# A change to a kernel

A Trainium2 kernel in raw Bass. Each change is traced through the code before it is run; then its result is given, and at the end why.

## The inputs

The reference program's inputs, by name, type and shape:

~~~text
x: float32 [6250, 512]
src: int32 [106250]
dst: int32 [106250]
edge_type_4: int32 [106250]
L0_gnn_self_W: float32 [512, 512]
L0_gnn_self_b: float32 [512]
L0_gnn_rel_W: float32 [4, 512, 512]
L0_gnn_rel_b: float32 [4, 512]
L0_gnn_ln1_w: float32 [512]
L0_gnn_ln1_b: float32 [512]
L0_gnn_W1: float32 [512, 1024]
L0_gnn_b1: float32 [1024]
L0_gnn_W2: float32 [1024, 512]
L0_gnn_b2: float32 [512]
L0_gnn_ln2_w: float32 [512]
L0_gnn_ln2_b: float32 [512]
L1_gnn_W_f: float32 [512, 4, 64]
L1_gnn_att_src_f: float32 [4, 64]
L1_gnn_att_dst_f: float32 [4, 64]
L1_gnn_bias_f: float32 [256]
L1_gnn_W_b: float32 [512, 4, 64]
L1_gnn_att_src_b: float32 [4, 64]
L1_gnn_att_dst_b: float32 [4, 64]
L1_gnn_bias_b: float32 [256]
L1_gnn_W_fuse: float32 [512, 512]
L1_gnn_b_fuse: float32 [512]
L1_gnn_bn_gamma: float32 [512]
L1_gnn_bn_beta: float32 [512]
~~~

## The kernel

This version passes the check below. Parts that the changes do not touch are left out, as marked.

~~~python
from contextlib import ExitStack
import concourse.bass as bass
from concourse import mybir
ALU = mybir.AluOpType
ACT = mybir.ActivationFunctionType
F32 = mybir.dt.float32
BF16 = mybir.dt.bfloat16
I32 = mybir.dt.int32
AX = mybir.AxisListType
P = 128
N = 6250
E = 106250
D = 512
R = 4
KD = D // P
# ... lines 16 to 19 left out
NB = (N + P - 1) // P
NPAD = NB * P
LAST = N - (NB - 1) * P
EC = 832
SG = 2
SE = SG * P
NG = (E + NB * (SE - 1)) // SE
NTILE = NG * SG
# ... lines 28 to 36 left out
TYPE_BITS = 2
LOCAL_BITS = 7
OTHER_BITS = 13
NODE_MASK = (1 << OTHER_BITS) - 1
KEY_AT = TYPE_BITS + OTHER_BITS
BASE = 3 << 28
LAST_KEY = 1.9999998807907104
PAD_NODE = NPAD - 1
COLS = 1024
TROWS = COLS // P
NTILE_UP = (NTILE + TROWS - 1) // TROWS * TROWS
NG_UP = NTILE_UP // SG
BT = 4
# ... lines 50 to 57 stand in the diff
    with eng.Fori(0, rounds) as j:
# ... lines 59 to 67 stand in the diff
def reused(k, ring):
    return not isinstance(k, int) or k >= ring
def program(nc, a):
    x, out = a["x"], a["out"]
    with ExitStack() as whole:
# ... lines 73 to 78 left out
        place_rows = [dram(f"place_rows{d}", (P * COLS + P, 1)) for d in range(2)]
        local_rows = [dram(f"local_rows{d}", (P * COLS, 1), BF16) for d in range(2)]
        fresh_rows = [dram(f"fresh_rows{d}", (P * COLS, 1)) for d in range(2)]
        names = set()
        def sems(ctx, text):
            got = []
            for n in text.split():
                assert n not in names, n
                names.add(n)
                got.append(ctx.enter_context(nc.semaphore(n)))
            return got
        def sb(ctx, name, shape, dt=F32):
            return ctx.enter_context(nc.sbuf_tensor(name, shape, dt))
# ... lines 92 to 99 stand in the diff
        group_block = sb(whole, "group_block", [P, 2, NG_UP], I32)
        recs = sb(whole, "recs", [P, 2, NTILE_UP])
# ... lines 102 to 113 stand in the diff
                    sort_and_project(nc, a, dict(locals()))
# ... lines 115 to 121 stand in the diff
                gat_edges(nc, a, dict(locals()))
            fuse(nc, a, dict(locals()))
def sort_units():
    first, second = [], []
    for d, to in ((0, first), (1, second)):
# ... lines 127 to 141 left out
def sort_plan(first_step, slot_us):
    cost = {0: 1.5, 1: 1.9, 2: 1.5}
    slots, ends, left, at = {}, [], slot_us[1], (first_step, 1)
    for n, (d, kind, q) in enumerate(sort_units()):
        for m, (stride, how) in enumerate(unit_stages(kind, q)):
            while left < cost[how] / 2:
                at = (at[0], at[1] + 1) if at[1] < R else (at[0] + 1, 0)
                left += slot_us[at[1]]
            slots.setdefault(at, []).append((n, m))
            left -= cost[how]
        ends.append(at)
# ... lines 153 to 159 stand in the diff
    with ExitStack() as ctx:
        w = room[:, 0:KD * W5].rearrange("p (k f) -> p k f", k=KD)
        bias = room[:, KD * W5:(KD + 1) * W5]
# ... lines 163 to 169 stand in the diff
        key_block = room[:, at:at + 2 * EC].rearrange("p (d c) -> p d c", d=2)
        signs = room[:, at + 2 * EC:at + 3 * EC]
        half_past = sb(ctx, "half_past", [P, NB])
# ... lines 173 to 175 left out
        missing_int = sb(ctx, "missing_int", [P, NB], I32)
# ... lines 177 to 181 left out
        xin = sb(ctx, "xinA", [P, 2, D])
        stats = sb(ctx, "statsA", [P, 2, 6])
        mv = sb(ctx, "mvA", [P, 2, 2])
        sd = sb(ctx, "sdA", [P, 2])
        rstd = sb(ctx, "rstdA", [P, 2])
        shift = sb(ctx, "shiftA", [P, 2])
# ... lines 188 to 192 left out
        (s_const, s_edge, s_bias, s_chain, s_key, s_half, s_above, s_counts, s_totals, s_padded,
         s_sort0, s_sort1, s_turned, s_back) = sems(
            ctx, "a_const a_edge a_bias a_chain a_key a_half a_above a_counts a_totals a_padded "
                 "a_sort0 a_sort1 a_turned a_back")
        (s_x0, s_x1, s_stats, s_mv, s_sd, s_rstd, s_shift, s_h, s_t, s_hT, s_o, s_copied, s_self,
         s_rel0, s_rel1, s_out0, s_out1) = sems(
            ctx, "a_x0 a_x1 a_stats a_mv a_sd a_rstd a_shift a_h a_t a_hT a_o a_copied a_self "
                 "a_rel0 a_rel1 a_out0 a_out1")
        s_w = sems(ctx, " ".join(f"a_w{i}" for i in range(R + 1)))
# ... lines 202 to 209 stand in the diff
        ops = {0: 2, 1: 4, 2: 2}
        done, held = {}, {}
        total, buf, latest = [0, 0], [1, 1], [None, None]
        before = {}
        for n, (d, kind, q) in enumerate(units):
            before[n], latest[d] = latest[d], n
            for m, (stride, how) in enumerate(unit_stages(kind, q)):
# ... lines 217 to 228 left out
        def _(pool):
            G = nc.gpsimd
            G.memset(ident[:], 0.0).then_inc(s_const, 1)
            G.memset(ones[:], 1.0).then_inc(s_const, 1)
            G.iota(row_int[:], [[P, 2]], base=0, channel_multiplier=1).then_inc(s_const, 1)
            pool.wait_ge(s_const, 3)
            G.affine_select(out=ident[:], in_=ident[:], compare_op=ALU.not_equal, fill=1.0, base=0,
                            pattern=[[-1, P]], channel_multiplier=1).then_inc(s_const, 1)
            G.iota(iota_row[:], [[1, P]], base=0, channel_multiplier=0,
                   allow_small_or_imprecise_dtypes=True).then_inc(s_const, 1)
# ... lines 239 to 255 stand in the diff
                             a["L0_gnn_rel_W"][r].rearrange("(k p) f -> p k f", p=P)).then_inc(s_w[r], 16)
            sp.dma_start(w[:, :, R * D:], a["L0_gnn_self_W"].rearrange("(k p) f -> p k f", p=P)).then_inc(s_w[R], 16)
            sp.dma_start(bias[:, 0:R * D], a["L0_gnn_rel_b"].rearrange("r f -> (r f)").partition_broadcast(P)).then_inc(s_bias, 16)
            sp.dma_start(bias[:, R * D:], a["L0_gnn_self_b"].partition_broadcast(P)).then_inc(s_bias, 16)
# ... lines 260 to 265 left out
        def _(dve):
            V = nc.vector
            chain = [0]
            def link(ins):
                chain[0] += 1
                ins.then_inc(s_chain, 1)
                dve.wait_ge(s_chain, chain[0])
            V.memset(eps_col[:], LN_EPS)
            for d in range(2):
# ... lines 275 to 280 stand in the diff
                V.tensor_copy(key_block[:, d, :], key_int).then_inc(s_key, 1)
                dve.wait_ge(s_key, d + 1)
            for d in range(2):
                link(V.tensor_scalar(key_int, edge[:, 1 - d], KEY_AT, BASE, ALU.logical_shift_left, ALU.bitwise_or))
                link(V.scalar_tensor_tensor(low, edge[:, d], float(R), edge[:, 2], ALU.mult, ALU.add))
                link(V.tensor_tensor(runs[:, d, 0, 0:EC].bitcast(I32), key_int, low, ALU.bitwise_or))
            link(V.tensor_scalar(pad_key[:], pad_key[:], KEY_AT + LOCAL_BITS, BASE, ALU.logical_shift_left, ALU.bitwise_or))
# ... lines 288 to 294 left out
            def count(d):
                dve.wait_ge(s_above, (d + 1) * NB)
                link(V.tensor_tensor(counts[:, d], above[:, d, 0:NB], above[:, d, 1:NB + 1], ALU.subtract))
                V.tensor_scalar(counts[:, d], counts[:, d], 0.5, None, ALU.mult).then_inc(s_counts, 1)
# ... lines 299 to 311 left out
            def stage(n, m):
# ... lines 313 to 317 left out
                if m == 0 and before[n] is not None:
                    dve.wait_ge(s_back, 2 * (before[n] + 1))
                elif m > 0:
                    dve.wait_ge(s_sort[d], done[n, m])
                if how == 1:
                    x = come.rearrange("p (m par two s) -> p m par two s", par=2, two=2, s=stride)
                    y = go.rearrange("p (m par two s) -> p m par two s", par=2, two=2, s=stride)
                    for par in range(2):
                        turned, kept = x[:, :, par, 1 - par, :], x[:, :, par, par, :]
                        V.scalar_tensor_tensor(y[:, :, par, 0, :], turned, -1.0, kept, ALU.mult, ALU.min).then_inc(s_sort[d], 1)
                        V.scalar_tensor_tensor(y[:, :, par, 1, :], turned, -1.0, kept, ALU.mult, ALU.max).then_inc(s_sort[d], 1)
# ... lines 329 to 331 left out
                if how == 2:
                    V.scalar_tensor_tensor(y[:, :, 0, :], x[:, :, 1, :], -1.0, x[:, :, 0, :], ALU.mult, ALU.min).then_inc(s_sort[d], 1)
                    V.scalar_tensor_tensor(y[:, :, 1, :], x[:, :, 1, :], -1.0, x[:, :, 0, :], ALU.mult, ALU.max).then_inc(s_sort[d], 1)
# ... lines 335 to 337 left out
            def tables(d):
                dve.wait_ge(s_back, 2 * (latest[d] + 1))
                bits = recs[:, d].bitcast(I32)
                if d == 0:
                    unpack(V, link, bits[:, 0:NTILE], scratch[:, 0:NTILE], flag[:, 0:NTILE], rel_idx[:], True, 0, local[:])
# ... lines 343 to 354 stand in the diff
                if 2 <= q < NB:
                    dve.wait_ge(s_rel_out[u], 8 * (q - u))
                    dve.wait_ge(s_base_out[u], 8 * (q - u))
                for i in range(R + 1):
                    if 0 <= q < NB:
# ... lines 360 to 378 stand in the diff
                        if i == 0 and k == FIRST[d]:
                            pad(d)
                    for n, m in slots.get((k, i), []):
                        stage(n, m)
            for d in range(2):
                tables(d)
        @block.scalar
        def _(act):
# ... lines 387 to 389 left out
            def count(some):
                for n in range(counted[0], min(counted[0] + some, 2 * NB)):
                    d, b = n // NB, n % NB
                    act.wait_ge(s_key, d + 1)
                    if n:
                        act.wait_ge(s_above, n)
                    S.activation(signs, key_block[:, d], ACT.Sign, bias=half_past[:, b:b + 1],
                                 accum_out=above[:, d, b + 1:b + 2]).then_inc(s_above, 1)
                counted[0] = min(counted[0] + some, 2 * NB)
            def back(n):
                d = units[n][0]
                act.wait_ge(s_turned, n + 1)
                if n == latest[d]:
                    for i in range(2):
                        S.copy(recs[:, d].rearrange("c (p j) -> c j p", j=TROWS)[:, 4 * i:4 * i + 4],
                               p_turn[:, i * 512:(i + 1) * 512].rearrange("c (j p) -> c j p", p=P)[:, :, 0:NTILE_UP // TROWS]).then_inc(s_back, 1)
# ... lines 406 to 412 stand in the diff
                    act.wait_ge(s_mv, k + 1)
                    S.activation(sd[:, u:u + 1], mv[:, u, 1:2], ACT.Sqrt, bias=eps_col[:]).then_inc(s_sd, 1)
                    act.wait_ge(s_shift, k + 1)
                    if k >= 2:
# ... lines 417 to 423 stand in the diff
                    act.wait_ge(s_t, k + 1)
# ... lines 425 to 430 stand in the diff
                    act.dma_start(g["rel_rows"].rearrange("(n r) f -> n (r f)", r=R)[q * P:(q + 1) * P],
                                  o[:, u, 0:R * D]).then_inc(s_rel_out[u], 16)
                    act.wait_ge(s_copied, q * (R + 1) + (R + 1))
                    act.dma_start(g["base_rows"][q * P:(q + 1) * P], o[:, u, R * D:]).then_inc(s_base_out[u], 16)
        @block.tensor
        def _(pe):
            T = nc.tensor
            def totals(d):
                pe.wait_ge(s_counts, d + 1)
                T.matmul(p_turn[:, d * 64:d * 64 + NB], ones[:], counts[:, d], start=True, stop=True).then_inc(s_totals, 1)
# ... lines 441 to 451 left out
            pe.wait_ge(s_const, NCONST)
            for k in range(NB + 2):
                u = k % 2
                if k < NB:
                    pe.wait_ge(s_h, k + 1)
# ... lines 457 to 482 left out
def unpack(V, link, recs, scratch, flag, idx, by_type, first, local):
    link(V.tensor_scalar(scratch, recs, KEY_AT, P - 1, ALU.logical_shift_right, ALU.bitwise_and))
    link(V.tensor_copy(local, scratch))
    link(V.tensor_scalar(scratch, recs, TYPE_BITS, NODE_MASK, ALU.logical_shift_right, ALU.bitwise_and))
    link(V.tensor_scalar(flag, scratch, float(N) - 0.5, float(P), ALU.is_ge, ALU.mult))
    link(V.tensor_tensor(local, local, flag, ALU.add))
    if by_type:
        link(V.tensor_scalar(idx, recs, NODE_MASK * R + R - 1, None, ALU.bitwise_and))
        link(V.tensor_scalar(idx, idx, float(NPAD * R - 1), None, ALU.min))
    else:
        link(V.tensor_scalar(idx, scratch, float(NPAD - 1), float(first), ALU.min, ALU.add))
def relational_edges(nc, a, g):
    acc, group_block = g["acc"], g["group_block"]
    ones, iota_row = g["ones"], g["iota_row"]
    sb, ps, sems = g["sb"], g["ps"], g["sems"]
    RING, RP = 4, 2
    W1 = D + 1
    with ExitStack() as ctx:
        rel_idx, local = g["rel_idx"], g["local"]
        stage = sb(ctx, "stageB", [P, RING, SG], I32)
# ... lines 503 to 520 stand in the diff
            sp.dma_start(g["w2"][:], a["L0_gnn_W2"].rearrange("(k p) f -> p k f", p=P)).then_inc(g["s_node_w"], 16)
            for d, t in enumerate("fb"):
                sp.dma_start(g["wg"][:, :, d * H * C:(d + 1) * H * C],
                             a["L1_gnn_W_" + t].rearrange("(k p) h c -> p k (h c)", p=P)).then_inc(g["s_node_w"], 16)
            def flat(rows, first):
                return rows[first:first + P * COLS].rearrange("(p c) o -> p (c o)", p=P)
            sp.wait_ge(s_sentinel, 1)
# ... lines 528 to 541 stand in the diff
            def step(k, u, r):
# ... lines 543 to 548 stand in the diff
            def step(k, u, r):
                pool.wait_ge(s_stage, k + 1)
                pool.nop(nofuse=True)
                if reused(k, RING):
                    pool.wait_ge(s_sum, k - (RING - 1))
                    pool.nop(nofuse=True)
                for j in range(SG):
                    nc.gpsimd.indirect_dma_start(
                        out=rows[u][j][:], out_offset=None, in_=g["rel_rows"],
                        in_offset=bass.IndirectOffsetOnAxis(ap=stage[:, u, j:j + 1], axis=0)).then_inc(s_rows[u], 16)
            run_steps(pool, NG, RING, 0, step)
        @block.vector
# ... lines 561 to 597 stand in the diff
                if live(k, NG):
                    if reused(k, RP):
                        dve.wait_ge(s_sum, k - 1)
                    for j in range(SG):
                        V.tensor_scalar(hot[:, u % RP, j], iota_row[:], local[:, bass.ds(k * SG + j, 1)], None,
# ... lines 603 to 613 stand in the diff
            def step(k, u, r):
                v = u % RP
                pe.wait_ge(s_hot, k * SG + SG)
                if reused(k, RP):
                    pe.wait_ge(s_add, k)
                pe.wait_ge(s_rows[u], r * (16 * SG) + 16 * SG)
                for j in range(SG):
                    T.matmul(p_sum[:, v, 0:D], hot[:, v, j], rows[u][j][:], start=(j == 0), stop=(j == SG - 1))
                    m = T.matmul(p_sum[:, v, D:W1], hot[:, v, j], ones[:, 0:1], start=(j == 0), stop=(j == SG - 1))
                m.then_inc(s_sum, 1)
            run_steps(pe, NG, RING, 0, step)
def relational_nodes(nc, a, g):
    acc, ident, eps_col = g["acc"], g["ident"], g["eps_col"]
    sb, ps, sems = g["sb"], g["ps"], g["sems"]
    W1C = D + 1
    W16 = 4 * H
    RING = 4
    with ExitStack() as ctx:
# ... lines 632 to 635 left out
        xin = sb(ctx, "xinC", [P, RING, D])
# ... lines 637 to 645 left out
        stats = sb(ctx, "statsC", [P, 3, 6])
        mv = sb(ctx, "mvC", [P, 3, 2])
        sd = sb(ctx, "sdC", [P, 3])
        rstd = sb(ctx, "rstdC", [P, 3])
        shift = sb(ctx, "shiftC", [P, 3])
# ... lines 651 to 656 left out
        s_w, s_set, s_wa, s_chain = sems(ctx, "c_w c_set c_wa c_chain")
# ... lines 658 to 667 left out
        def _(sp):
# ... lines 669 to 675 left out
            def step(k, u, r):
                if reused(k, RING):
                    sp.wait_ge(s_z, k - (RING - 1))
                sp.dma_start(xin[:, u], x_rows(a["x"], k)).then_inc(s_in[u], 16)
                sp.dma_start(y[:, u], x_rows(g["base_rows"], k)).then_inc(s_in[u], 16)
            run_steps(sp, NB, RING, 0, step)
        @block.vector
        def _(dve):
            V = nc.vector
            chain = [0]
            def link(ins):
                chain[0] += 1
                ins.then_inc(s_chain, 1)
                dve.wait_ge(s_chain, chain[0])
# ... lines 690 to 706 left out
            def norm(src, i, k, s_mv, s_sd, own, first):
                own(V.bn_stats(stats[:, i], src), k, first)
                dve.nop(nofuse=True)
                V.bn_aggr(mv[:, i], stats[:, i]).then_inc(s_mv, 1)
                dve.wait_ge(s_sd, k + 1)
                own(V.reciprocal(rstd[:, i:i + 1], sd[:, i:i + 1]), k, first + 1)
                own(V.scalar_tensor_tensor(shift[:, i:i + 1], mv[:, i, 0:1], -1.0, rstd[:, i:i + 1],
                                           ALU.mult, ALU.mult), k, first + 2)
            def step(k, u, r):
# ... lines 716 to 756 left out
        def _(act):
# ... lines 758 to 760 left out
            def step(k, u, r):
# ... lines 762 to 814 left out
        def _(pe):
# ... lines 816 to 819 left out
            def step(k, u, r):
# ... lines 821 to 865 left out
            run_steps(pe, NB, RING, 2, step)
def gat_scores(nc, a, g):
# ... lines 868 to 876 stand in the diff
        block = ctx.enter_context(nc.Block())
        @block.sync
        def _(sp):
            for d in range(2):
                firsts = g["place_rows"][d][1:1 + NBATCH * BE].rearrange("(k e) o -> o k e", e=BE)[:, :, 0]
                sp.dma_start(g["first"][d * H:(d + 1) * H], firsts.broadcast_to([H, NBATCH]),
                             allow_slow_non_contiguous=True).then_inc(s_first, 16)
        @block.gpsimd
        def _(pool):
            nc.gpsimd.memset(parts[:], 0.0).then_inc(s_zero, 1)
        @block.vector
        def _(dve):
            V = nc.vector
            chain = [0]
            def link(ins):
                chain[0] += 1
                ins.then_inc(s_chain, 1)
                dve.wait_ge(s_chain, chain[0])
            dve.wait_ge(s_zero, 1)
            link(V.tensor_copy(rest[:], aD[:]))
            for i in range(PARTS):
                for d in range(2):
# ... lines 899 to 912 stand in the diff
    sb, ps, sems = g["sb"], g["ps"], g["sems"]
    RING, R2 = 5, 2
    UNROLL = RING * R2
# ... lines 916 to 923 left out
    with ExitStack() as ctx:
        stage = sb(ctx, "stageE", [P, RING, TB], I32)
        rows = [sb(ctx, f"rowsE{i}", [P, TB, ROW]) for i in range(RING)]
        place = sb(ctx, "placeE", [P, R2, 2 * BE], BF16)
# ... lines 928 to 945 left out
        (s_stage, s_hotT, s_hot, s_e, s_scaled, s_leaky, s_ahead, s_top, s_diff, s_drop, s_kept, s_carried, s_change, s_c,
         s_factor, s_w, s_weight, s_local, s_msg, s_msg_act, s_sum, s_add, s_set) = sems(
            ctx, "e_stage e_hotT e_hot e_e e_scaled e_leaky e_ahead e_top e_diff e_drop e_kept e_carried e_change e_c "
                 "e_factor e_w e_weight e_local e_msg e_msg_act e_sum e_add e_set")
        s_rows = sems(ctx, " ".join(f"e_rows{i}" for i in range(RING)))
        s_place, s_fresh = sems(ctx, "e_place0 e_place1"), sems(ctx, "e_fresh0 e_fresh1")
        block = ctx.enter_context(nc.Block())
        @block.gpsimd
        def _(pool):
            def step(k, u, r):
                u5 = u % RING
                pool.wait_ge(s_stage, k + 1)
                pool.nop(nofuse=True)
                for n, i in enumerate(ORDER):
                    if reused(k, RING):
                        pool.wait_ge(s_sum, (k - RING) * GB + (n + 1))
                        pool.nop(nofuse=True)
                    for t in range(i * SG, i * SG + SG):
# ... lines 964 to 970 stand in the diff
                v = u % R2
                if reused(k, R2):
                    sp.wait_ge(s_hotT, k - 1)
                    sp.nop(nofuse=True)
                for d in range(2):
                    sp.dma_start(place[:, v, d * BE:(d + 1) * BE],
                                 g["local_rows"][d][bass.ds(k * BE, BE)].rearrange("e o -> (o e)").partition_broadcast(P)).then_inc(s_place[v], 16)
                if reused(k, R2):
                    sp.wait_ge(s_top, k - 1)
                    sp.nop(nofuse=True)
# ... lines 981 to 987 stand in the diff
            AHEAD = 3
            def copy_index(k, u, r):
                if reused(k, RING):
                    act.wait_ge(s_rows[u % RING], r * (UNROLL // RING * 16 * TB) + u // RING * (16 * TB))
                S.copy(stage[:, u % RING].rearrange("p (d j) -> p d j", d=2), idx[:, :, bass.ds(k * BT, BT)]).then_inc(s_stage, 1)
            def step(k, u, r):
                if live(k, NBATCH):
                    copy_index(k, u, r)
                if live(k - AHEAD, NBATCH):
                    q, v = k - AHEAD, (u - AHEAD) % R2
                    act.wait_ge(s_e, q + 1)
                    if reused(q, 1):
                        act.wait_ge(s_leaky, q)
                    S.mul(scaled[:], p_e[0:H2, v], SLOPE).then_inc(s_scaled, 1)
                if live(k - AHEAD - 1, NBATCH):
                    q, v, w = k - AHEAD - 1, (u - AHEAD - 1) % R2, (u - AHEAD - 1) % RING
                    act.wait_ge(s_w, q + 1)
                    if reused(q, R2):
                        act.wait_ge(s_msg, q - 1)
                        act.wait_ge(s_msg_act, (q - 1) * (BT * H))
                    S.activation(p_weight, p_w, ACT.Exp).then_inc(s_local, 1)
                    S.activation(weight[:, v].rearrange("p j c -> p (j c)"), p_w, ACT.Exp).then_inc(s_weight, 1)
                    S.copy(p_local.rearrange("p (d j) -> p d j", d=2), local[:, :, bass.ds(q * BT, BT)]).then_inc(s_local, 1)
                    act.wait_ge(s_weight, q + 1)
                    act.nop(nofuse=True)
                    for j in range(BT):
                        for h in range(H):
                            at = rows[w][:, BT + j, h * HW:(h + 1) * HW]
                            S.activation(at, at, ACT.Copy, scale=weight[:, v, j, H + h:H + h + 1]).then_inc(s_msg_act, 1)
                if live(k - AHEAD, NBATCH):
                    q, v = k - AHEAD, (u - AHEAD) % R2
                    act.wait_ge(s_drop, q + 1)
# ... lines 1020 to 1026 stand in the diff
            V.memset(top[:], NEVER).then_inc(s_set, 1)
            PIECE = (2 * NB * TW + PIECES - 1) // PIECES
            dve.wait_ge(s_set, 1)
            eye = ident[0:H2, 0:H2]
            def make_hotT(k, u, r):
                v = u % R2
                dve.wait_ge(s_place[v], r * (UNROLL // R2 * 32) + u // R2 * 32 + 32)
                if reused(k, R2):
                    dve.wait_ge(s_e, k - 1)
                V.tensor_scalar(hotT[:, v], place[:, v], part_col[:], None, ALU.is_equal).then_inc(s_hotT, 1)
# ... lines 1037 to 1039 left out
            def gather_sums(f, v, blocks):
                n0 = PIECES
                for n, i in enumerate(ORDER):
                    d, b = i // 2, blocks[n]
                    dve.wait_ge(s_sum, f * GB + (n + 1))
                    if i % 2 == 0:
                        if n == 0:
                            dve.wait_ge(s_add, f * EACH + PIECES)
                            dve.wait_ge(s_factor, f + 1)
                        for h in range(H):
                            at = acc[:, bass.ds(b * TW + h * HW, HW)]
                            V.scalar_tensor_tensor(at, at, factor[:, v, d * H + h:d * H + h + 1], p_s[:, i, h * HW:(h + 1) * HW],
                                                   ALU.mult, ALU.add).then_inc(s_add, 1)
# ... lines 1053 to 1056 left out
            def step(k, u, r):
# ... lines 1058 to 1067 left out
                if live(k - 1, NBATCH):
# ... lines 1069 to 1080 left out
                    V.tensor_tensor_scan(top[:, v][:, ::-1], fresh[:, v, 1:BE + 1][:, ::-1], p_ahead[0:H2, 0:BE][:, ::-1], NEVER,
                                         ALU.add, ALU.max).then_inc(s_top, 1)
# ... lines 1083 to 1085 left out
                    if reused(q, R2):
                        dve.wait_ge(s_w, q - 1)
                    V.tensor_tensor(e[:, v], p_e[0:H2, v], top[:, v], ALU.subtract).then_inc(s_diff, 1)
                if live(k - 2, NBATCH):
# ... lines 1090 to 1092 left out
                    dve.wait_ge(s_local, 2 * q + 2)
                    V.tensor_tensor(hot[:, v], iota_row[:].unsqueeze(1).broadcast_to([P, TB, P]),
                                    p_local.unsqueeze(2).broadcast_to([P, TB, P]), ALU.is_equal).then_inc(s_hot, 1)
                if live(k - 3, NBATCH):
                    blocks = [block_of(k - 3, 0), block_of(k - 3, 1)]
                if live(k - 2, NBATCH):
                    q, v, w = k - 2, u % R2, (u - 2) % RING
                    at = rows[w][:, 0:BT, 0:TW].rearrange("p j (h c) -> p j h c", h=H)
                    V.tensor_tensor(at, at, p_weight.rearrange("p (j c) -> p j c", j=BT)[:, :, 0:H].unsqueeze(3).broadcast_to([P, BT, H, HW]), ALU.mult).then_inc(s_msg, 1)
                if live(k - 3, NBATCH):
                    blocks += [block_of(k - 3, 2), block_of(k - 3, 3)]
                if live(k - 2, NBATCH):
                    q, v = k - 2, u % R2
                    dve.wait_ge(s_c, q + 1)
                    if reused(q, R2):
                        dve.wait_ge(s_add, (q - 1) * EACH + PIECES)
# ... lines 1109 to 1115 stand in the diff
            def block_of(q, n):
                return pe.value_load(group_block[0:1, n % 2, bass.ds(q * 2 + n // 2, 1)], min_val=0, max_val=2 * NB - 1)
            def step(k, u, r):
                blocks = []
                if live(k - 3, NBATCH):
# ... lines 1121 to 1123 left out
                for n, i in enumerate(ORDER):
                    if live(k - 3, NBATCH):
# ... lines 1126 to 1129 left out
                        if reused(q, 1):
                            pe.wait_ge(s_add, (q - 1) * EACH + n0 + ADDS[n])
# ... lines 1132 to 1137 left out
                if live(k, NBATCH):
# ... lines 1139 to 1147 left out
                    pe.wait_ge(s_rows[u5], r * (UNROLL // RING * 16 * TB) + u // RING * (16 * TB) + 16 * TB)
# ... lines 1149 to 1153 left out
                if live(k - 1, NBATCH):
# ... lines 1155 to 1160 left out
                    pe.wait_ge(s_diff, q + 1)
                    pe.nop(nofuse=True)
                    for j in range(BT):
# ... lines 1164 to 1170 stand in the diff
    HC = H * C
    GB = 4
    GN = GB * P
    NFULL = (NB + GB - 1) // GB
    RING = 5
    sides = acc[:, 0:2 * NB * TW].rearrange("p (d w) -> p d w", d=2)
    heads = acc[:, 0:2 * NB * TW].rearrange("p (d j c) -> p d j c", d=2, c=HW)
    groups = [range(i * GB, min((i + 1) * GB, NB)) for i in range(NFULL)]
    with ExitStack() as ctx:
# ... lines 1180 to 1185 left out
        stats = sb(ctx, "statsF", [P, KD, NFULL, 6])
        mv = sb(ctx, "mvF", [P, KD, 2])
        scale = sb(ctx, "scaleF", [P, KD])
        shift = sb(ctx, "shiftF", [P, KD])
# ... lines 1190 to 1192 left out
        (s_vec, s_w, s_vecT, s_cols, s_inv, s_comb, s_t, s_combT, s_f, s_fused, s_stats, s_mv, s_sd,
         s_chain, s_scale, s_shift, s_z, s_zT, s_y) = sems(
            ctx, "f_vec f_w f_vecT f_cols f_inv f_comb f_t f_combT f_f f_fused f_stats f_mv f_sd "
                 "f_chain f_scale f_shift f_z f_zT f_y")
        s_mid = sems(ctx, " ".join(f"f_mid{i}" for i in range(RING)))
# ... lines 1198 to 1222 left out
            def link(ins):
                chain[0] += 1
                ins.then_inc(s_chain, 1)
                dve.wait_ge(s_chain, chain[0])
# ... lines 1227 to 1338 left out
    for name, fill in (("src", NPAD), ("dst", NPAD), ("edge_type_4", 0)):
# ... lines 1340 to 1353 left out
~~~

## The check

Each version is built for the chip and then run in the instruction-level simulator with its race detector on. The run must end, and the outputs must be finite and agree with the reference within bounds. A version can fail by a data race, a semaphore race, a deadlock, NaN or inf, wrong values, a read of memory that it has not written, or a refusal by the build. The simulator fills memory that was never written with NaN and refuses most reads of bytes that still belong to an earlier tile.

## Change 1, to the kernel above

~~~diff
--- before.py
+++ after.py
@@ -50,8 +50,8 @@
 BE = BT * P
 NBATCH = NTILE_UP // BT
 NEVER = -3.0e38
-def run_steps(eng, total, unroll, lag, step):
-    lead = 1 + (lag + unroll - 1) // unroll
+def run_steps(eng, total, unroll, lag, step, least=0):
+    lead = max(least, 1 + (lag + unroll - 1) // unroll)
     for k in range(lead * unroll):
         step(k, k % unroll, k // unroll)
     rounds = total // unroll - lead
@@ -59,9 +59,6 @@
         for u in range(unroll):
             step(j * unroll + (lead * unroll + u), u, j + lead)
     for k in range(unroll * (rounds + lead), total + lag):
-        step(k, k % unroll, k // unroll)
-def all_steps(total, unroll, lag, step):
-    for k in range(total + lag):
         step(k, k % unroll, k // unroll)
 def live(k, total):
     return not isinstance(k, int) or 0 <= k < total
@@ -92,8 +89,6 @@
         def ps(ctx, name, shape, dt=F32):
             return ctx.enter_context(nc.psum_tensor(name, shape, dt))
         ident = sb(whole, "ident", [P, P])
-        ones = sb(whole, "ones", [P, P])
-        ones_last = sb(whole, "ones_last", [P, P])
         iota_row = sb(whole, "iota_row", [P, P])
         part_col = sb(whole, "part_col", [P, 1])
         eps_col = sb(whole, "eps_col", [P, 1])
@@ -102,12 +97,15 @@
         aD = sb(whole, "aD", [P, 2, NB, H])
         with ExitStack() as sums:
             acc = sb(sums, "acc", [P, NB * 2 * TW])
+            node_room = sb(sums, "node_room", [P, COLS])
+            node_local = node_room[:].bitcast(BF16)[:, 0:2 * NTILE_UP].rearrange("p (d c) -> p d c", d=2)
             with ExitStack() as layer0:
                 w1 = sb(layer0, "w1C", [P, KD, FF])
                 w2 = sb(layer0, "w2C", [P, KF, D])
                 wg = sb(layer0, "wgC", [P, KD, D])
                 (s_node_w,) = sems(layer0, "node_w")
                 with ExitStack() as tables:
+                    ones = sb(tables, "ones", [P, P])
                     rel_idx = sb(tables, "rel_idx", [P, NTILE], I32)
                     local = sb(tables, "local0", [P, NTILE])
                     in_order = sb(tables, "in_order", [P, 2, COLS])
@@ -115,7 +113,6 @@
                     relational_edges(nc, a, dict(locals()))
                 relational_nodes(nc, a, dict(locals()))
             with ExitStack() as attention:
-                local = sb(attention, "local", [P, 2, NTILE_UP])
                 parts = sb(attention, "parts", [P, 2, NB, PARTS, 2 * H], BF16)
                 first = sb(attention, "first", [2 * H, NBATCH])
                 gat_scores(nc, a, dict(locals()))
@@ -153,7 +150,7 @@
     return slots, ends
 def sort_and_project(nc, a, g):
     ident, ones, iota_row, eps_col = g["ident"], g["ones"], g["iota_row"], g["eps_col"]
-    ones_last, group_block, part_col, in_order = g["ones_last"], g["group_block"], g["part_col"], g["in_order"]
+    group_block, part_col, in_order = g["group_block"], g["part_col"], g["in_order"]
     recs, rel_idx, local, room = g["recs"], g["rel_idx"], g["local"], g["acc"]
     sb, ps, sems = g["sb"], g["ps"], g["sems"]
     W5 = (R + 1) * D
@@ -163,7 +160,7 @@
         o = room[:, (KD + 1) * W5:(KD + 3) * W5].rearrange("p (v f) -> p v f", v=2)
         runs = room[:, (KD + 3) * W5:(KD + 3) * W5 + 4 * COLS].rearrange("p (d b c) -> p d b c", d=2, b=2)
         edge = sb(ctx, "edge", [P, 3, EC], I32)
-        scratch = sb(ctx, "scratchA", [P, NTILE_UP], I32)
+        scratch = g["node_room"][:, 0:NTILE_UP].bitcast(I32)
         flag = sb(ctx, "flagA", [P, NTILE_UP])
         key_int, low = scratch[:, 0:EC], flag[:, 0:EC].bitcast(I32)
         at = (KD + 3) * W5 + 4 * COLS
@@ -202,8 +199,8 @@
         s_sort = [s_sort0, s_sort1]
         s_x = [s_x0, s_x1]
         s_rel_out, s_base_out = [s_rel0, s_rel1], [s_out0, s_out1]
-        NCONST = 9
-        FIRST, PER_STEP, BURST = [6, 12], 9, 10
+        NCONST = 8
+        FIRST, PER_STEP = [6, 12], 12
         units = sort_units()
         slots, ends = sort_plan(FIRST[0], [0.7, 2.45, 2.45, 2.45, 2.45])
         assert min(at for at, got in slots.items() if any(units[n][0] for n, _ in got)) >= (FIRST[1], 1)
@@ -239,17 +236,15 @@
             G.iota(pad_key[:], [[1, NB], [0, 2]], base=0, channel_multiplier=0).then_inc(s_const, 1)
             for d in range(2):
                 G.memset(runs[:, d, 0, EC:COLS], LAST_KEY).then_inc(s_const, 1)
-            G.affine_select(out=ones_last[:], in_=ones[:], compare_op=ALU.is_ge, fill=0.0, base=LAST - 1,
-                            pattern=[[0, P]], channel_multiplier=-1).then_inc(s_const, 1)
         @block.sync
         def _(sp):
-            for i, name in enumerate(("src", "dst", "edge_type_4")):
-                sp.dma_start(edge[:, i], a[name]).then_inc(s_edge, 16)
             def load(k):
                 if k >= 2:
                     sp.wait_ge(s_h, k - 1)
                 sp.dma_start(xin[:, k % 2], x_rows(a["x"], k)).then_inc(s_x[k % 2], 16)
             load(0)
+            for i, name in enumerate(("src", "dst", "edge_type_4")):
+                sp.dma_start(edge[:, i], a[name]).then_inc(s_edge, 16)
             load(1)
             for r in range(R):
                 sp.dma_start(w[:, :, r * D:(r + 1) * D],
@@ -275,6 +270,21 @@
                 V.memset(above[:, d, 0:1], float(EC)).then_inc(s_half, 1)
             dve.wait_ge(s_const, NCONST)
             V.tensor_scalar(half_past[:], iota_row[:, 0:NB], -1.0, -0.5, ALU.mult, ALU.add).then_inc(s_half, 1)
+            def norm(k):
+                u = k % 2
+                dve.wait_ge(s_x[u], k // 2 * 16 + 16)
+                V.bn_stats(stats[:, u], xin[:, u]).then_inc(s_stats, 1)
+                dve.wait_ge(s_stats, k + 1)
+                if k >= 2:
+                    dve.wait_ge(s_h, k - 1)
+                dve.nop(nofuse=True)
+                V.bn_aggr(mv[:, u], stats[:, u]).then_inc(s_mv, 1)
+                dve.wait_ge(s_sd, k + 1)
+                V.reciprocal(rstd[:, u:u + 1], sd[:, u:u + 1]).then_inc(s_rstd, 1)
+                dve.wait_ge(s_rstd, k + 1)
+                V.scalar_tensor_tensor(shift[:, u:u + 1], mv[:, u, 0:1], -1.0, rstd[:, u:u + 1],
+                                       ALU.mult, ALU.mult).then_inc(s_shift, 1)
+            norm(0)
             dve.wait_ge(s_edge, 48)
             for d in range(2):
                 link(V.tensor_scalar(key_int, edge[:, 1 - d], LOCAL_BITS, None, ALU.logical_shift_right))
@@ -343,12 +353,6 @@
                 link(V.tensor_scalar(scratch[:, 0:NG_UP], bits.rearrange("p (g s) -> p g s", s=SG)[:, :, 0],
                                      KEY_AT + LOCAL_BITS, 63, ALU.logical_shift_right, ALU.bitwise_and))
                 link(V.tensor_scalar(group_block[:, d], scratch[:, 0:NG_UP], float(NB - 1), float(d * NB), ALU.min, ALU.add))
-            for i in range(R + 1):
-                dve.wait_ge(s_w[i], 16)
-            for c in range(KD):
-                own = w[:, c, R * D + c * P:R * D + (c + 1) * P]
-                V.tensor_tensor(own, own, ident[:], ALU.add).then_inc(s_self, 1)
-            dve.wait_ge(s_bias, 32)
             last = max(slots)
             for k in range(max(NB + 2, last[0] + 1)):
                 q, u = k - 2, k % 2
@@ -360,19 +364,14 @@
                         dve.wait_ge(s_o, q * (R + 1) + (i + 1))
                         V.tensor_tensor(o[:, u, i * D:(i + 1) * D], p_o[:, i], bias[:, i * D:(i + 1) * D],
                                         ALU.add).then_inc(s_copied, 1)
-                    if i == 0 and k < NB:
-                        dve.wait_ge(s_x[u], k // 2 * 16 + 16)
-                        V.bn_stats(stats[:, u], xin[:, u]).then_inc(s_stats, 1)
-                        dve.wait_ge(s_stats, k + 1)
-                        if k >= 2:
-                            dve.wait_ge(s_h, k - 1)
-                        dve.nop(nofuse=True)
-                        V.bn_aggr(mv[:, u], stats[:, u]).then_inc(s_mv, 1)
-                        dve.wait_ge(s_sd, k + 1)
-                        V.reciprocal(rstd[:, u:u + 1], sd[:, u:u + 1]).then_inc(s_rstd, 1)
-                        dve.wait_ge(s_rstd, k + 1)
-                        V.scalar_tensor_tensor(shift[:, u:u + 1], mv[:, u, 0:1], -1.0, rstd[:, u:u + 1],
-                                               ALU.mult, ALU.mult).then_inc(s_shift, 1)
+                    if i == 0 and 0 < k < NB:
+                        norm(k)
+                    if i == 0 and k == 1:
+                        dve.wait_ge(s_w[R], 16)
+                        for c in range(KD):
+                            own = w[:, c, R * D + c * P:R * D + (c + 1) * P]
+                            V.tensor_tensor(own, own, ident[:], ALU.add).then_inc(s_self, 1)
+                        dve.wait_ge(s_bias, 32)
                     for d in range(2):
                         if i == 1 and k == FIRST[d] - 1:
                             count(d)
@@ -406,7 +405,6 @@
                 else:
                     for i in range(2):
                         S.copy(runs[:, d, 1 - held[n], i * 512:(i + 1) * 512], p_turn[:, i * 512:(i + 1) * 512]).then_inc(s_back, 1)
-            count(BURST)
             for k in range(NB + 3):
                 u = k % 2
                 if k < NB:
@@ -417,7 +415,6 @@
                         act.wait_ge(s_t, k - 1)
                     S.activation(h[:, u], xin[:, u], ACT.Relu, scale=rstd[:, u:u + 1],
                                  bias=shift[:, u:u + 1]).then_inc(s_h, 1)
-                    count(PER_STEP)
                 for n in back_at.get(k, []):
                     back(n)
                 if k < NB:
@@ -425,6 +422,7 @@
                     if k >= 2:
                         act.wait_ge(s_o, (k - 1) * (R + 1))
                     S.copy(hT[:, u], p_t[:]).then_inc(s_hT, 1)
+                    count(PER_STEP)
                 if 0 <= k - 2 < NB:
                     q = k - 2
                     act.wait_ge(s_copied, q * (R + 1) + R)
@@ -503,18 +501,24 @@
         rows = [[sb(ctx, f"rowsB{i}{j}", [P, D]) for j in range(SG)] for i in range(RING)]
         hot = sb(ctx, "hotB", [P, RP, SG, P])
         p_sum = ps(ctx, "p_sumB", [P, RP, 1024])
+        p_zero = ps(ctx, "p_zeroB", [P, 2, 512])
         in_order = g["in_order"]
         part_int = sb(ctx, "part_intB", [P, COLS], I32)
-        flag = sb(ctx, "flagB", [P, COLS])
+        flag = part_int[:].bitcast(F32)
         place = sb(ctx, "placeB", [P, COLS])
-        place_bf = sb(ctx, "place_bfB", [P, 2, COLS], BF16)
-        before = [sb(ctx, "beforeB", [P, COLS]), flag]
+        place_bf = sb(ctx, "place_bfB", [P, COLS], BF16)
+        before = [g["node_room"][:], place[:]]
         sentinel = sb(ctx, "sentinelB", [1, P])
         s_hot, s_sum, s_add, s_stage = sems(ctx, "b_hot b_sum b_add b_stage")
+        s_clear, s_zeroed = sems(ctx, "b_clear b_zeroed")
         s_chain, s_sentinel, s_place, s_placed, s_before, s_fresh, s_local, s_strips = sems(
             ctx, "b_chain b_sentinel b_place b_placed b_before b_fresh b_local b_strips")
         s_rows = sems(ctx, " ".join(f"b_rows{i}" for i in range(RING)))
+        HALF = 24 * 512
+        REST = NB * W1 - 2 * HALF
         block = ctx.enter_context(nc.Block())
+        def half(i):
+            return acc[:, i * HALF:(i + 1) * HALF].rearrange("p (n c) -> p n c", c=512)
         @block.sync
         def _(sp):
             sp.dma_start(g["w1"][:], a["L0_gnn_W1"].rearrange("(k p) f -> p k f", p=P)).then_inc(g["s_node_w"], 16)
@@ -528,14 +532,14 @@
             for d in range(2):
                 sp.dma_start(g["place_rows"][d][0:1].rearrange("e o -> o e"), sentinel[:, 0:1]).then_inc(s_placed, 16)
                 sp.wait_ge(s_local, d + 1)
-                sp.dma_start(flat(g["local_rows"][d], 0), place_bf[:, d]).then_inc(s_strips, 16)
+                sp.dma_start(flat(g["local_rows"][d], 0), place_bf[:]).then_inc(s_strips, 16)
                 sp.wait_ge(s_place, d + 1)
                 sp.dma_start(flat(g["place_rows"][d], 1), in_order[:, d]).then_inc(s_placed, 16)
                 sp.wait_ge(s_placed, 32 * (d + 1))
-                sp.dma_start(before[d][:], flat(g["place_rows"][d], 0)).then_inc(s_before, 16)
+                sp.dma_start(before[d], flat(g["place_rows"][d], 0)).then_inc(s_before, 16)
             for d in range(2):
                 sp.wait_ge(s_fresh, d + 1)
-                sp.dma_start(flat(g["fresh_rows"][d], 0), before[d][:]).then_inc(s_strips, 16)
+                sp.dma_start(flat(g["fresh_rows"][d], 0), before[d]).then_inc(s_strips, 16)
             sp.wait_ge(s_strips, 64)
         @block.scalar
         def _(act):
@@ -543,6 +547,10 @@
                 if reused(k, RING):
                     act.wait_ge(s_rows[u], r * (16 * SG))
                 nc.scalar.copy(stage[:, u], rel_idx[:, bass.ds(k * SG, SG)]).then_inc(s_stage, 1)
+                if isinstance(k, int) and k == RING - 1:
+                    act.wait_ge(s_zeroed, 1)
+                    nc.scalar.copy(half(1), p_zero[:, 1].unsqueeze(1).broadcast_to([P, HALF // 512, 512])).then_inc(s_clear, 1)
+                    nc.scalar.copy(acc[:, 2 * HALF:NB * W1], p_zero[:, 1, 0:1].broadcast_to([P, REST])).then_inc(s_clear, 1)
             run_steps(act, NG, RING, 0, step)
         @block.gpsimd
         def _(pool):
@@ -561,37 +569,61 @@
         def _(dve):
             V = nc.vector
             V.memset(sentinel[:], -1.0).then_inc(s_sentinel, 1)
-            V.memset(acc[:, 0:NB * W1], 0.0).then_inc(s_add, 1)
+            V.memset(p_zero[:], 0.0).then_inc(s_zeroed, 1)
+            dve.wait_ge(s_zeroed, 1)
+            V.tensor_copy(half(0), p_zero[:, 0].unsqueeze(1).broadcast_to([P, HALF // 512, 512])).then_inc(s_add, 1)
             chain = [0]
             def link(ins):
                 chain[0] += 1
                 ins.then_inc(s_chain, 1)
                 dve.wait_ge(s_chain, chain[0])
-            def locals_of(d):
-                bits = in_order[:, d].bitcast(I32)
-                link(V.tensor_scalar(part_int[:], bits, KEY_AT, P - 1, ALU.logical_shift_right, ALU.bitwise_and))
-                link(V.tensor_copy(place[:], part_int[:]))
-                link(V.tensor_scalar(part_int[:], bits, TYPE_BITS, NODE_MASK, ALU.logical_shift_right, ALU.bitwise_and))
-                link(V.tensor_scalar(flag[:], part_int[:], float(N) - 0.5, float(P), ALU.is_ge, ALU.mult))
-            def places_of(d):
-                bits = in_order[:, d].bitcast(I32)
-                link(V.tensor_tensor(place[:], place[:], flag[:], ALU.add))
-                V.tensor_copy(place_bf[:, d], place[:]).then_inc(s_local, 1)
-                link(V.tensor_scalar(part_int[:], bits, KEY_AT + LOCAL_BITS, 63, ALU.logical_shift_right, ALU.bitwise_and))
-                V.scalar_tensor_tensor(in_order[:, d], part_int[:], float(2 * P), place[:], ALU.mult, ALU.add).then_inc(s_place, 1)
-                dve.wait_ge(s_place, d + 1)
-            def fresh_of(d):
-                dve.wait_ge(s_before, 16 * (d + 1))
-                dve.wait_ge(s_place, d + 1)
-                link(V.tensor_tensor(before[d][:], in_order[:, d], before[d][:], ALU.not_equal))
-                V.tensor_scalar(before[d][:], before[d][:], NEVER, None, ALU.mult).then_inc(s_fresh, 1)
             def strips(k):
-                if k in (1, 3):
-                    locals_of(k // 2)
-                if k in (2, 4):
-                    places_of(k // 2 - 1)
-                if k in (5, 7):
-                    fresh_of(k // 2 - 2)
+                d, n = (k - 8) // 8, (k - 8) % 8
+                if 0 <= d < 2:
+                    bits = in_order[:, d].bitcast(I32)
+                    if n == 0:
+                        link(V.tensor_scalar(part_int[:], bits, KEY_AT, P - 1, ALU.logical_shift_right, ALU.bitwise_and))
+                    if n == 1:
+                        link(V.tensor_copy(place[:], part_int[:]))
+                    if n == 2:
+                        link(V.tensor_scalar(part_int[:], bits, TYPE_BITS, NODE_MASK, ALU.logical_shift_right, ALU.bitwise_and))
+                    if n == 3:
+                        link(V.tensor_scalar(flag, part_int[:], float(N) - 0.5, float(P), ALU.is_ge, ALU.mult))
+                    if n == 4:
+                        link(V.tensor_tensor(place[:], place[:], flag, ALU.add))
+                    if n == 5:
+                        if d:
+                            dve.wait_ge(s_strips, 16)
+                        V.tensor_copy(place_bf[:], place[:]).then_inc(s_local, 1)
+                    if n == 6:
+                        link(V.tensor_scalar(part_int[:], bits, KEY_AT + LOCAL_BITS, 63, ALU.logical_shift_right, ALU.bitwise_and))
+                    if n == 7:
+                        V.scalar_tensor_tensor(in_order[:, d], part_int[:], float(2 * P), place[:], ALU.mult, ALU.add).then_inc(s_place, 1)
+                        dve.wait_ge(s_place, d + 1)
+                if k == 36:
+                    dve.wait_ge(s_strips, 64)
+                d, n = (k - 36) // 6, (k - 36) % 6
+                if 0 <= d < 2:
+                    recs, scratch, mark, node = g["recs"][:, d].bitcast(I32), part_int[:, 0:NTILE_UP], place[:, 0:NTILE_UP], g["node_local"][:, d]
+                    if n == 0:
+                        link(V.tensor_scalar(scratch, recs, KEY_AT, P - 1, ALU.logical_shift_right, ALU.bitwise_and))
+                    if n == 1:
+                        link(V.tensor_copy(node, scratch))
+                    if n == 2:
+                        link(V.tensor_scalar(scratch, recs, TYPE_BITS, NODE_MASK, ALU.logical_shift_right, ALU.bitwise_and))
+                    if n == 3:
+                        link(V.tensor_scalar(mark, scratch, float(N) - 0.5, float(P), ALU.is_ge, ALU.mult))
+                    if n == 4:
+                        link(V.tensor_tensor(node, node, mark, ALU.add))
+                    if n == 5:
+                        link(V.tensor_scalar(recs, scratch, float(NPAD - 1), float(d * NPAD), ALU.min, ALU.add))
+                d = (k - 26) // 2
+                if d in (0, 1) and k % 2 == 0:
+                    dve.wait_ge(s_before, 16 * (d + 1))
+                    dve.wait_ge(s_place, d + 1)
+                    link(V.tensor_tensor(before[d], in_order[:, d], before[d], ALU.not_equal))
+                if d in (0, 1) and k % 2 == 1:
+                    V.tensor_scalar(before[d], before[d], NEVER, None, ALU.mult).then_inc(s_fresh, 1)
             def step(k, u, r):
                 if isinstance(k, int):
                     strips(k)
@@ -603,11 +635,13 @@
                                         ALU.is_equal).then_inc(s_hot, 1)
                 if live(k - 1, NG):
                     b = dve.value_load(group_block[0:1, 0, bass.ds(k - 1, 1)], min_val=0, max_val=NB - 1)
+                    if isinstance(k, int) and k == 1:
+                        dve.wait_ge(s_clear, 2)
                     dve.wait_ge(s_sum, k)
                     dve.wait_ge(s_add, k)
                     at = acc[:, bass.ds(b * W1, W1)]
                     V.tensor_tensor(at, at, p_sum[:, (u + 1) % RP, 0:W1], ALU.add).then_inc(s_add, 1)
-            run_steps(dve, NG, RING, 1, step)
+            run_steps(dve, NG, RING, 1, step, 13)
         @block.tensor
         def _(pe):
             T = nc.tensor
@@ -868,9 +902,6 @@
     aD, parts = g["aD"], g["parts"]
     sb, sems = g["sb"], g["sems"]
     with ExitStack() as ctx:
-        bits = g["recs"][:].bitcast(I32)
-        scratch = sb(ctx, "scratchD", [P, NTILE_UP], I32)
-        flag = sb(ctx, "flagD", [P, NTILE_UP])
         rest = sb(ctx, "restD", [P, 2, NB, H])
         first_int = sb(ctx, "first_intD", [2 * H, NBATCH], I32)
         s_chain, s_first, s_zero = sems(ctx, "d_chain d_first d_zero")
@@ -899,14 +930,12 @@
                     link(V.tensor_copy(parts[:, d, :, i, d * H:(d + 1) * H], rest[:, d]))
                     if i < PARTS - 1:
                         link(V.tensor_tensor(rest[:, d], rest[:, d], parts[:, d, :, i, d * H:(d + 1) * H], ALU.subtract))
-            for d in range(2):
-                unpack(V, link, bits[:, d], scratch[:], flag[:], bits[:, d], False, d * NPAD, g["local"][:, d])
             dve.wait_ge(s_first, 32)
             link(V.tensor_copy(first_int[:], g["first"][:]))
             link(V.tensor_scalar(first_int[:], first_int[:], 2 * P - 1, None, ALU.bitwise_and))
             link(V.tensor_copy(g["first"][:], first_int[:]))
 def gat_edges(nc, a, g):
-    acc, local, parts, first = g["acc"], g["local"], g["parts"], g["first"]
+    acc, local, parts, first = g["acc"], g["node_local"], g["parts"], g["first"]
     idx = g["recs"][:].bitcast(I32)
     group_block = g["group_block"]
     ident, iota_row, part_col = g["ident"], g["iota_row"], g["part_col"]
@@ -964,7 +993,7 @@
                         nc.gpsimd.indirect_dma_start(
                             out=rows[u5][:, t], out_offset=None, in_=g["gat_rows"],
                             in_offset=bass.IndirectOffsetOnAxis(ap=stage[:, u5, t:t + 1], axis=0)).then_inc(s_rows[u5], 16)
-            all_steps(NBATCH, UNROLL, 0, step)
+            run_steps(pool, NBATCH, UNROLL, 0, step)
         @block.sync
         def _(sp):
             def step(k, u, r):
@@ -981,7 +1010,7 @@
                 for d in range(2):
                     sp.dma_start(fresh[d * H:(d + 1) * H, v],
                                  g["fresh_rows"][d][bass.ds(k * BE, BE + 1)].rearrange("e o -> (o e)").partition_broadcast(H)).then_inc(s_fresh[v], 16)
-            all_steps(NBATCH, UNROLL, 0, step)
+            run_steps(sp, NBATCH, UNROLL, 0, step)
         @block.scalar
         def _(act):
             S = nc.scalar
@@ -1020,7 +1049,7 @@
                     if reused(q, R2):
                         act.wait_ge(s_change, q - 1)
                     S.activation(kept[:, v:v + 1], drop[:, v:v + 1], ACT.Exp).then_inc(s_kept, 1)
-            all_steps(NBATCH, UNROLL, AHEAD + 1, step)
+            run_steps(act, NBATCH, UNROLL, AHEAD + 1, step)
         @block.vector
         def _(dve):
             V = nc.vector
@@ -1109,7 +1138,7 @@
                     V.tensor_scalar(factor[:, v], p_c, 1.0, None, ALU.add).then_inc(s_factor, 1)
                 if live(k - 3, NBATCH):
                     gather_sums(k - 3, (u - 3) % R2, blocks)
-            all_steps(NBATCH, UNROLL, 3, step)
+            run_steps(dve, NBATCH, UNROLL, 3, step)
         @block.tensor
         def _(pe):
             T = nc.tensor
@@ -1164,7 +1193,7 @@
                         t = T.transpose(p_w[:, j * H2:(j + 1) * H2], e[:, v, j * P:(j + 1) * P], ident[0:H2, 0:H2])
                     t.then_inc(s_w, 1)
             parts_flat = parts[:].rearrange("p d b i c -> p (d b i c)")
-            all_steps(NBATCH, UNROLL, 3, step)
+            run_steps(pe, NBATCH, UNROLL, 3, step)
 def fuse(nc, a, g):
     acc, ident, eps_col = g["acc"], g["ident"], g["eps_col"]
     sb, ps, sems = g["sb"], g["ps"], g["sems"]
~~~

### Trace

1. Diff, hunk by hunk.
- `run_steps` gains `least`; `all_steps` goes.
- `ones_last` goes; `ones` moves to the `tables` stack; `node_room` [P,1024] joins `sums`, with bf16 view `node_local`; `local` of `attention` goes.
- Projection: `scratch` becomes a view of `node_room`; NCONST 9 to 8; PER_STEP 9 to 12, BURST gone; `load(0)` precedes the edge loads; `norm(0)` runs early; `s_w`/`s_self`/`s_bias` work moves to k == 1; `count` moves after `hT`.
- Relational edges: `p_zero` (2 banks), `s_clear`, `s_zeroed`; `flag`, `before`, `place_bf` share bytes; `strips` is spread over k = 8..47; `least` = 13.
- Scores: unpacking removed. GAT edges: five loops become `run_steps`; `local` is bf16.

2. Constants. NB = 49, NG = 463, NTILE = 926, NTILE_UP = 928, NBATCH = 232, W1 = 513, LAST = 106. `node_local` needs 2·928 = 1856 bf16 elements; the room holds 2048. `scratch` takes 928 words of 1024.

3. NCONST. Increments of `s_const`: ident, ones, row_int (3), affine_select (4), iota_row (5), pad_key (6), two `runs` memsets (8). Removing the `ones_last` select gives 8, so the waits can be met and cover everything.

4. Does the early `norm(0)` lock up? It waits for `s_x[0]` 16, which `load(0)` now gives first, then for `s_sd` 1. ACT at k = 0 waits `s_mv` 1, takes the Sqrt, then waits `s_shift` 1. ACT's three left-out opening lines cannot be judged; all printed `s_half` increments precede `norm(0)` on DVE. ACT then waits `s_t` 1 (PE needs only `s_const` 8 and `s_h` 1 in the printed lines), and runs twelve Signs behind `s_key` 1, which DVE raises after `norm(0)` without needing ACT again. No cycle.

5. Counts. DVE at k = 5, i = 1 waits `s_above` 49. ACT has done 12·5 = 60 by the end of its k = 4 count, which stands before its `s_copied` wait of that step. For d = 1, DVE at k = 11 waits 98; 12·9 = 108, capped to 98, is reached at ACT k = 8. Both are met from steps DVE has already fed.

6. Removed block: waits on `s_w[0..R]`, then `s_self`, then `s_bias`. Now only `s_w[R]` is waited at k = 1. The add touches `w[:, c, R*D + ...]`, which only the self weight DMA writes, so DVE's own read is ordered. Does PE still wait for the four relation weights? DMA completion is not FIFO per issuing engine, as the Trainium skill's "DMA: Bandwidth & Descriptors" states. PE's matmul lines are left out. Five separate semaphores fit a per-relation wait on PE, but no printed line proves it. Open risk. The `s_bias` wait at k = 1 precedes the first bias read at k = 2.

7. Does the `s_self` move block PE? `norm(1)` needs ACT step 1, which needs step 0's `s_t` 1 and `s_key` 1. PE step 1 can wait for `s_self`; DVE reaches it right after `norm(1)`, whose inputs come from ACT's Sqrt before ACT waits `s_t` 2. It closes.

8. Clearing `acc`. HALF = 12288, two halves make 24576, REST = 25137 − 24576 = 561, so all NB·W1 columns are covered. The memset of `p_zero` raises `s_zeroed`; DVE and ACT both wait for it. DVE then reads bank index 0, ACT bank index 1 of `p_zero`: distinct banks. `p_sum` uses 4 banks and `p_zero` 2, six in all. ACT issues its copies at k = 3, needing no gather; DVE at k = 1 waits `s_clear` 2 and `s_add` 1, the latter raised by its own half. The zero-stride source touches 512 words per partition though it yields 12288 elements. "ScalarE: Activation LUTs" gives 4K as maximum free dim for PSUM; the source footprint is within it and the dims are 24 and 512. Whether the iteration count is meant instead is not stated: a small build risk.

9. `strips`, d = 0, k = 8..15. n = 3 writes `flag` over `part_int`, element for element at equal size, after the link of n = 2. n = 4 consumes it before n = 6 overwrites it. n = 7 reads `part_int` and `place` and is waited through `s_place`. For d = 1, k = 21 rewrites `place_bf` after `s_strips` 16; only the first `local_rows` DMA can have been issued, since the next needs `s_local` 2. No mixed increments.

10. `before[1]` is `place`. SP writes it after `s_local` 2, `s_place` 2 and `s_placed` 64; DVE's last reads of `place` are at k = 21 and 23. DVE next touches it at k = 28 behind `s_before` 32. `before[0]` is `node_room`, whose last user ended with the previous block.

11. Can the `s_before` 16 wait at k = 26 be met by the wrong DMA? SP may issue the second read-back without waiting for the first on `s_before`. What orders them? The first read-back is followed by waits for `s_place` 2 and a place DMA that must complete to reach `s_placed` 64; SP has no wait on `s_before` for the first read-back itself. The old version had this chain too, with both `s_place` increments preceding the DVE wait, and the check accepted it; the stretch gives the first read-back more time, not less. It is a residual concern that this change does not widen.

12. k = 36 waits `s_strips` 64: two local and two fresh DMAs, fed by `s_fresh` 2 at k = 29. Only then are `part_int`, `place` and `node_room` reused. Cases end at k = 47; the lead is 13·4 = 52 integer steps. Rounds = 115 − 13 = 102, tail 460..463, where `strips` matches nothing. Values up to 255 are exact in bf16. `recs` becomes min(node, NPAD−1) + d·NPAD, the same formula as the removed `unpack`; the printed relational edges use `rel_idx` and `local`, not `recs`.

13. GAT loops. Lags 0, 0, 4, 3, 3 with unroll 10 give leads 1, 1, 2, 2, 2. PE and DVE enter the loop at k = 20, tail from 230 to 234. Slots: 10 is divisible by 5 and 2, so `(u-3) % R2` and `(u-2) % RING` match the real k. ACT waits on `s_rows` for (2r + u//5)·16·TB, the earlier uses of that slot; `s_place` waits r·160 + u//2·32 + 32, right for k = 10r + u. `live` and `reused` handle expressions. Clearing of `acc` pieces and some conditions are left out; PIECES below 20 cannot be confirmed.

14. Names and space. `ones` is used in printed code only inside `tables`. Relational nodes gain 4096 − 1024 = 3072 bytes per partition; GAT edges lose 4352. The total cannot be formed. `p_local` takes a bf16 source through an ACT copy, legal.

15. Weighing. No printed line yields a certain fault. The riskiest new access is the PE read of relation weights after the dropped `s_w` waits, on lines left out; next is reuse of `node_room`, closed by `dve.wait_ge(s_strips, 64)`. If it fails, a race on the weights is the likeliest form, then a build refusal. The forecast is a pass.

Verdict before the run: it passes the check (chance of passing: 73 in 100).

### Result

The version passed the check. It also gave the right result on a Trainium2 chip.

## Why change 1 passed

A near version failed with a data race:

~~~text
PsumBankConflict: PSUM bank conflict (core 0): Activation READ(p_zeroB) and the earlier DVE READ(p_zeroB) both use PSUM bank 4, partitions 0-31, and nothing orders them: the earlier instruction is DVE instruction #1173 and engine Activation is only synchronized with DVE instructions through #1172.
Prior Instruction I-5427 : DVE TensorCopy wait:S[b_zeroed]>=1 out=[dt.float32@acc_set:[[25480, 128], [1, 12288]]] in=[dt.float32@p_zeroB_set:[[512, 128], [0, 24], [1, 512]]]  update:S[b_add]++1
Current Instruction I-5232 : ACT TensorCopy wait:S[b_zeroed]>=1 out=[dt.float32@acc_set+12288:[[25480, 128], [1, 12288]]] in=[dt.float32@p_zeroB_set:[[512, 128], [0, 24], [1, 512]]]  update:S[b_clear]++1
~~~

From that version to this one:

~~~diff
--- before.py
+++ after.py
@@ -502,5 +502,5 @@
         hot = sb(ctx, "hotB", [P, RP, SG, P])
         p_sum = ps(ctx, "p_sumB", [P, RP, 1024])
-        p_zero = ps(ctx, "p_zeroB", [P, 512])
+        p_zero = ps(ctx, "p_zeroB", [P, 2, 512])
         in_order = g["in_order"]
         part_int = sb(ctx, "part_intB", [P, COLS], I32)
@@ -550,6 +550,6 @@
                 if isinstance(k, int) and k == RING - 1:
                     act.wait_ge(s_zeroed, 1)
-                    nc.scalar.copy(half(1), p_zero[:].unsqueeze(1).broadcast_to([P, HALF // 512, 512])).then_inc(s_clear, 1)
-                    nc.scalar.copy(acc[:, 2 * HALF:NB * W1], p_zero[:, 0:1].broadcast_to([P, REST])).then_inc(s_clear, 1)
+                    nc.scalar.copy(half(1), p_zero[:, 1].unsqueeze(1).broadcast_to([P, HALF // 512, 512])).then_inc(s_clear, 1)
+                    nc.scalar.copy(acc[:, 2 * HALF:NB * W1], p_zero[:, 1, 0:1].broadcast_to([P, REST])).then_inc(s_clear, 1)
             run_steps(act, NG, RING, 0, step)
         @block.gpsimd
@@ -572,5 +572,5 @@
             V.memset(p_zero[:], 0.0).then_inc(s_zeroed, 1)
             dve.wait_ge(s_zeroed, 1)
-            V.tensor_copy(half(0), p_zero[:].unsqueeze(1).broadcast_to([P, HALF // 512, 512])).then_inc(s_add, 1)
+            V.tensor_copy(half(0), p_zero[:, 0].unsqueeze(1).broadcast_to([P, HALF // 512, 512])).then_inc(s_add, 1)
             chain = [0]
             def link(ins):
~~~

The most fragile place is the clearing of `acc` by two engines at once. After `V.memset(p_zero[:], 0.0)` raises `s_zeroed`, DVE copies `half(0)` and ACT copies `half(1)`, and nothing orders those copies against each other.

`p_zero = ps(ctx, "p_zeroB", [P, 2, 512])` keeps this right. One slot is 512 fp32, or 2 KiB, a whole bank. DVE reads `p_zero[:, 0]`, and both ACT copies read `p_zero[:, 1]`.

The near version had `[P, 512]`. Its message names DVE I-5427 and ACT I-5232, both reading PSUM bank 4, each after only `b_zeroed` >= 1. The destinations are disjoint (`acc_set` and `acc_set+12288`), so the shared source bank is the fault. The rule stands in the message and in the Trainium skill's "PSUM — Partial Sum Buffer": two engines on one bank and quadrant collide, reads against reads included.

`p_sum` takes four banks, so PE stays clear of both slots. The three copies cover 12288 + 12288 + 561 = 25137 = `NB * W1` columns. `dve.wait_ge(s_clear, 2)` at k = 1 holds the first addition until ACT's parts are done. ACT issues them at k = 3 without waiting on `s_rows`, so no cycle forms. The near version on a chip: not run.

The trace in hindsight. The forecast was right. Step 8 decided it: separate banks for the two readers, full coverage, and `s_clear` 2 before the first addition. Step 6 and the ranking in step 15 rested on left-out PE lines for the relation weights. The pass shows that the check found no race there, and the chip run gave the right result. The build also accepted the 24 by 512 broadcast source doubted in step 8, and the space left unsummed in step 14. Step 11's doubt about two read-backs sharing `s_before` was not flagged by the check. The right chip result shows no harm in that run, but does not prove an order between the DMAs.

To carry over. When a clear or copy is split between ScalarE and VectorE with a PSUM source, check that each engine reads its own bank or quadrant, or that a semaphore orders them, even if both only read and their destinations are disjoint.
